# Rescheduled iteration plan for a fused attention and FFN kernel, with new column placement and wait distances for the score tiles in PSUM

A Trainium2 kernel in raw Bass, reviewed for correctness before it was run.

## The reference

~~~python
import numpy as np
import jax
import jax.numpy as jnp
def _softmax(x, axis=-1):
    return jax.nn.softmax(x, axis=axis)
def _gelu(x):
    return jax.nn.gelu(x, approximate=True)
def _silu(x):
    return jax.nn.silu(x)
def _sigmoid(x):
    return jax.nn.sigmoid(x)
def _layernorm(x, axis=-1, eps=1e-05):
    m = jnp.mean(x, axis=axis, keepdims=True)
    v = jnp.var(x, axis=axis, keepdims=True)
    return (x - m) / jnp.sqrt(v + eps)
def _scatter_add(tgt, idx, src, axis=0):
    return tgt.at[idx].add(src)
def _segment_sum(src, seg, n):
    return jax.ops.segment_sum(src, seg, n)
kernel_name = 'mk_seq_postln_d1_jaxref_r4_1cc643'
def setup_inputs(seed: int=0):
    np.random.seed(seed)
    _w = jnp.asarray
    def _L0_attn_setup():
        import jax, jax.numpy as jnp
        import numpy as np
        B, T, C = (4, 512, 256)
        H = 16
        D = C // H
        key = jax.random.key(seed)
        k1, k2, k3, k4, k5 = jax.random.split(key, 5)
        s = 0.02
        return {'x': jax.random.normal(k1, (B, T, C), dtype=jnp.float32), 'Wqkv': jax.random.normal(k2, (C, 3 * C), dtype=jnp.float32) * s, 'bqkv': jnp.zeros((3 * C,), dtype=jnp.float32), 'Wout': jax.random.normal(k3, (C, C), dtype=jnp.float32) * s, 'bout': jnp.zeros((C,), dtype=jnp.float32)}
    _L0_attn_in = _L0_attn_setup()
    def _L0_ffn_setup():
        import jax, jax.numpy as jnp
        import numpy as np
        D_IN, D_HID = (256, 1024)
        def _ternary(key, shape):
            return jax.random.randint(key, shape, -1, 2).astype(jnp.float32)
        def _tlin(x, w, s):
            return jnp.einsum('bsi,oi->bso', x, w) * s
        key = jax.random.key(seed)
        ks = jax.random.split(key, 12)
        inv = lambda fan: 1.0 / np.sqrt(fan).astype(np.float32)
        return {'x': jax.random.normal(ks[0], (4, 512, D_IN), dtype=jnp.float32), 'w1_w': _ternary(ks[1], (D_HID, D_IN)), 'w1_s': jax.random.uniform(ks[2], (D_HID,), dtype=jnp.float32) * inv(D_IN), 'w2_w': _ternary(ks[3], (D_HID, D_IN)), 'w2_s': jax.random.uniform(ks[4], (D_HID,), dtype=jnp.float32) * inv(D_IN), 'h1_w': _ternary(ks[5], (D_HID, D_HID)), 'h1_s': jax.random.uniform(ks[6], (D_HID,), dtype=jnp.float32) * inv(D_HID), 'h2_w': _ternary(ks[7], (D_HID, D_HID)), 'h2_s': jax.random.uniform(ks[8], (D_HID,), dtype=jnp.float32) * inv(D_HID), 'w3_w': _ternary(ks[9], (D_IN, D_HID)), 'w3_s': jax.random.uniform(ks[10], (D_IN,), dtype=jnp.float32) * inv(D_HID)}
    _L0_ffn_in = _L0_ffn_setup()
    _d = {'L0_attn_x': _L0_attn_in['x'], 'L0_attn_Wqkv': _L0_attn_in['Wqkv'], 'L0_attn_bqkv': _L0_attn_in['bqkv'], 'L0_attn_Wout': _L0_attn_in['Wout'], 'L0_attn_bout': _L0_attn_in['bout'], 'L0_ffn_w1_w': _L0_ffn_in['w1_w'], 'L0_ffn_w1_s': _L0_ffn_in['w1_s'], 'L0_ffn_w2_w': _L0_ffn_in['w2_w'], 'L0_ffn_w2_s': _L0_ffn_in['w2_s'], 'L0_ffn_h1_w': _L0_ffn_in['h1_w'], 'L0_ffn_h1_s': _L0_ffn_in['h1_s'], 'L0_ffn_h2_w': _L0_ffn_in['h2_w'], 'L0_ffn_h2_s': _L0_ffn_in['h2_s'], 'L0_ffn_w3_w': _L0_ffn_in['w3_w'], 'L0_ffn_w3_s': _L0_ffn_in['w3_s']}
    _x0 = _d['L0_attn_x']
    _d['L0_attn_x'] = jax.random.normal(jax.random.fold_in(jax.random.key(seed), 1), (16, 512, 256), dtype=_x0.dtype)
    del _x0
    return _d
def reference(L0_attn_x, L0_attn_Wqkv, L0_attn_bqkv, L0_attn_Wout, L0_attn_bout, L0_ffn_w1_w, L0_ffn_w1_s, L0_ffn_w2_w, L0_ffn_w2_s, L0_ffn_h1_w, L0_ffn_h1_s, L0_ffn_h2_w, L0_ffn_h2_s, L0_ffn_w3_w, L0_ffn_w3_s):
    def _L0_attn_ref(x, Wqkv, bqkv, Wout, bout):
        import jax, jax.numpy as jnp
        import numpy as np
        B, T, C = (4, 512, 256)
        H = 16
        D = C // H
        b, t, c = x.shape
        scale = D ** (-0.5)
        qkv = x @ Wqkv + bqkv
        qkv = qkv.reshape(b, t, 3, H, D)
        q = qkv[:, :, 0].transpose(0, 2, 1, 3)
        k = qkv[:, :, 1].transpose(0, 2, 1, 3)
        v = qkv[:, :, 2].transpose(0, 2, 1, 3)
        att = jnp.einsum('bhqd,bhkd->bhqk', q, k) * scale
        causal = jnp.tril(jnp.ones((t, t), dtype=bool))
        att = jnp.where(causal, att, -jnp.inf)
        att = jax.nn.softmax(att, axis=-1)
        y = jnp.einsum('bhqk,bhkd->bhqd', att, v)
        y = y.transpose(0, 2, 1, 3).reshape(b, t, c)
        return y @ Wout + bout
    def _L0_ffn_ref(x, w1_w, w1_s, w2_w, w2_s, h1_w, h1_s, h2_w, h2_s, w3_w, w3_s):
        import jax, jax.numpy as jnp
        import numpy as np
        D_IN, D_HID = (256, 1024)
        def _ternary(key, shape):
            return jax.random.randint(key, shape, -1, 2).astype(jnp.float32)
        def _tlin(x, w, s):
            return jnp.einsum('bsi,oi->bso', x, w) * s
        h = jax.nn.silu(_tlin(x, w1_w, w1_s)) * _tlin(x, w2_w, w2_s)
        h = jax.nn.gelu(_tlin(h, h1_w, h1_s), approximate=False)
        h = jax.nn.gelu(_tlin(h, h2_w, h2_s), approximate=False)
        return _tlin(h, w3_w, w3_s)
    x = L0_attn_x
    x = _layernorm(x + _L0_attn_ref(x, L0_attn_Wqkv, L0_attn_bqkv, L0_attn_Wout, L0_attn_bout), axis=-1)
    x = _layernorm(x + _L0_ffn_ref(x, L0_ffn_w1_w, L0_ffn_w1_s, L0_ffn_w2_w, L0_ffn_w2_s, L0_ffn_h1_w, L0_ffn_h1_s, L0_ffn_h2_w, L0_ffn_h2_s, L0_ffn_w3_w, L0_ffn_w3_s), axis=-1)
    return x
_drawn_inputs = setup_inputs
def setup_inputs(seed=0):
    import zlib
    import numpy as np
    out = dict(_drawn_inputs(seed))
    spreads = {'L0_attn_bqkv': (0.0, 0.1), 'L0_attn_bout': (0.0, 0.1)}
    factors = {'L0_attn_Wqkv': 4.786,
     'L0_ffn_w1_w': 8.0,
     'L0_ffn_w1_s': 8.0,
     'L0_ffn_w2_w': 8.0,
     'L0_ffn_w2_s': 8.0,
     'L0_ffn_h1_w': 8.0,
     'L0_ffn_h1_s': 8.0,
     'L0_ffn_h2_w': 8.0,
     'L0_ffn_h2_s': 8.0,
     'L0_ffn_w3_w': 8.0,
     'L0_ffn_w3_s': 8.0}
    for name, (base, spread) in spreads.items():
        noise = np.random.default_rng([zlib.crc32(name.encode()), seed]).standard_normal(out[name].shape)
        drawn = base * np.exp(spread * noise) if base else spread * noise
        out[name] = jnp.asarray(drawn.astype(out[name].dtype))
    for name, factor in factors.items():
        out[name] = (out[name] * factor).astype(out[name].dtype)
    return out
~~~

## The kernel before

This version passed the check below.

Parts that the change does not touch are left out, as marked.

~~~python
from contextlib import ExitStack
import numpy as np
import concourse.bass as bass
from concourse import mybir
F32 = mybir.dt.float32
F32R = mybir.dt.float32r
BF16 = mybir.dt.bfloat16
I32 = mybir.dt.int32
ACT = mybir.ActivationFunctionType
ALU = mybir.AluOpType
AX_X = mybir.AxisListType.X
P = 128
B, T, C = 16, 512, 256
H = 16
D = C // H
HID = 1024
SCALE = float(D) ** -0.5
EPS = 1e-5
NEG = -3.0e38
LOW_CHUNK = 2048
LOW_BITS = 0xFFF
CB = C // P
KB = HID // P
TB = T // P
HALF = T // 2
G = 4
NG = H // G
PAIRS = G // 2
PARTS = 4
SROWS = PARTS * D
NM_ROWS = 32 + G
VW = D + 1
NP_BUF = 4
MISC = 3
def plan_iteration():
    steps = []
    def add(kind, off, *args):
        steps.append((kind, off, args))
    def exps(g, between):
        e = 0
        for kt in range(TB):
            for p in range(PAIRS):
                add("exp", 0, g, kt, p)
                steps.extend(between.get(e, []))
                e += 1
            if kt:
                add("pv", 0, g, kt - 1)
    def last_pv(g):
        add("pv", 0, g, TB - 1)
        add("o_out", 0, g)
        add("stack", 0 if g + 2 < NG else 1, (g + 2) % NG)
    def hidden(layer, off, half, g, early, after):
        for j in range(KB):
            if j >= early:
                add(layer, off, half, j)
            if j == early:
                last_pv(g)
                for k in range(early):
                    add("h_act", off, layer, half, k)
                    add("h_rest", off, layer, half, k)
            if j >= early:
                add("h_act", off, layer, half, j)
                steps.extend(after.get(j, []))
                add("h_rest", off, layer, half, j)
    def maxes(off, g):
        return [("max", off, (g, t, p)) for t in reversed(range(TB)) for p in range(PAIRS)]
    def gated(off, half, at, others):
        between = {e: list(more) for e, more in others.items()}
        for e, n in at:
            between.setdefault(e, []).append(("gu", off, (half, n)))
            if n:
                between[e].append(("ffn_hi", off, (half, n - 1)))
        return between
    m = maxes(0, 1)
    add("table", 0, "Exp", 0)
    add("y", -1, 0)
    exps(0, {0: [("y", -1, (1,))], 1: [("qk", 0, (3,))], 2: [("ln1_stats", -1, ()), m[0]], 3: [("h2", -2, (1, 0))],
             4: [m[1]], 5: [("h2", -2, (1, 1))], 6: [m[2]]})
    add("table", 0, "Gelu", 1)
    hidden("h2", -2, 1, 0, 2, {2: [m[3]], 3: [m[4]], 4: [m[5]], 5: [m[6], m[7]], 6: [("neg_max", 0, (1,))]})
    add("table", 0, "Exp", 2)
    add("ffn_out", -2, 1)
    m = maxes(0, 2)
    steps.append(m[0])
    add("ln1", -1)
    add("load_xT", 1)
    exps(1, gated(-1, 0, [(3, 0), (4, 1), (4, 2), (5, 3), (5, 4), (6, 5), (6, 6), (7, 7)],
                  {1: [("x1_turn", -1, (0,))], 2: [m[1], ("x1_turn", -1, (1,))], 5: [("ln2_stats", -2, (1,))]}))
    add("load_x", 0)
    add("table", 0, "Gelu", 3)
    steps.append(m[2])
    add("ffn_hi", -1, 0, KB - 1)
    add("ln2", -2, 1)
    hidden("h1", -1, 0, 1, 0, {0: [m[3]], 1: [m[4]], 2: [m[5]], 3: [m[6], m[7]], 4: [("neg_max", 0, (2,))]})
    m = maxes(0, 3)
    add("table", 0, "Exp", 4)
    add("qk", 1, 0)
    exps(2, {0: [("h2", -1, (0, 0))], 1: [m[0]], 2: [m[1]], 3: [("h2", -1, (0, 1))], 4: [m[2]], 6: [m[3]]})
    add("table", 0, "Gelu", 5)
    hidden("h2", -1, 0, 2, 2, {2: [m[4]], 3: [m[5]], 4: [m[6], m[7]], 5: [("neg_max", 0, (3,))], 6: [("qk", 1, (1,))]})
    add("table", 0, "Exp", 6)
    add("ffn_out", -1, 0)
    m = maxes(1, 0)
    add("gu", -1, 1, 0)
    exps(3, gated(-1, 1, [(0, 1), (2, 2), (3, 3), (4, 4), (5, 5), (6, 6), (6, 7)],
                  {1: [m[0]], 2: [("ln2_stats", -1, (0,))], 5: [("ln2", -1, (0,))]}))
    add("table", 0, "Gelu", 7)
    steps.append(m[1])
    add("ffn_hi", -1, 1, KB - 1)
    add("qk", 1, 2)
    hidden("h1", -1, 1, 3, 0, {0: [m[2], ("v", 1, (0,)), ("den", 0, ())], 1: [m[3], ("v", 1, (1,))],
                               2: [m[4], ("v", 1, (2,)), ("rec_save", 0, ())],
                               3: [m[5], ("v", 1, (3,)), ("rec_load", 0, ())],
                               4: [m[6], m[7]], 5: [("neg_max", 1, (0,))], 6: [("den_turn", 0, ())]})
    return steps
STEPS = plan_iteration()
BANKED = [s for s in STEPS if s[0] in
          ("qk", "v", "gu", "h1", "h2", "ffn_out", "y", "x1_turn", "neg_max")]
def ring_banks():
    at, banks = 0, {}
    for kind, off, args in STEPS:
        n = 2 if kind == "den_turn" else 1 if (kind, off, args) in BANKED else 0
        for m in range(n):
            key = (kind, off, args + (m,)) if kind == "den_turn" else (kind, off, args)
            banks[key] = at % MISC
            at += 1
    return banks
BANKS = ring_banks()
def steps_of(i):
    return [s for s in STEPS if i is None or 0 <= i + s[1] < B]
def over(nc, base, name, shape, dt):
    return nc.alloc_sbuf_tensor_at(name, shape, dt, offset=base)
def build(nc, x, xT, w_qk, w_v, w_out, w_ffn, cols_in, b_out, s3, out):
    with ExitStack() as ctx:
        def sb(name, shape, dt=F32):
            return ctx.enter_context(nc.sbuf_tensor(name, shape, dt))
        def psum(name, shape):
            return ctx.enter_context(nc.psum_tensor(name, shape, F32))
        def sem(name):
            return ctx.enter_context(nc.semaphore(name))
        def dram(name, shape):
            return nc.dram_tensor(name, shape, F32, kind="Internal").ap()
# ... lines 143 to 147 left out
        FFN = (W1, W2, H1, H2, W3)
# ... lines 149 to 208 left out
        f_ready, y_ready, r_ready = map(sem, ("f_ready", "y_ready", "r_ready"))
        qk_hi, exp_done, tanh_done, x_hi, h_full = map(sem, ("qk_hi", "exp_done", "tanh_done", "x_hi", "h_full"))
        o_out, nm_hi_done, x1_hi, v_copied = map(sem, ("o_out", "nm_hi_done", "x1_hi", "v_copied"))
        qk_lo, m_done, nm_lo_done, gated, ffn_full, h_lo = map(sem, ("qk_lo", "m_done", "nm_lo_done", "gated", "ffn_full", "h_lo"))
        x1_lo, rc_done, o_norm, ln1, ln2 = map(sem, ("x1_lo", "rc_done", "o_norm", "ln1", "ln2"))
        mask_done, x_lo, xr_ready, ln1_pow, ln2_pow = map(sem, ("mask_done", "x_lo", "xr_ready", "ln1_pow", "ln2_pow"))
        consts, setup_v, setup_t, passed = map(sem, ("consts", "setup_v", "setup_t", "passed"))
        tables = sem("tables")
        LN1, LN2 = 7, 12
        TABLES = sum(kind == "table" for kind, _, _ in STEPS)
        N_PARAMS = 6
        SAVES = 16 * 5
        N_CONSTS = 9
        def need(eng, s, n):
            if not (isinstance(n, int) and n <= 0):
                eng.wait_ge(s, n)
        def held(eng):
            eng.sem_inc(passed, 1)
        def pipeline(eng, body):
            for i in (-1, 0, 1, 2):
                body(i, steps_of(i))
            with eng.Fori(3, B - 1) as i:
                body(i, steps_of(None))
            for i in (B - 1, B, B + 1):
                body(i, steps_of(i))
        def e_of(g, kt, p):
            return (g * TB + kt) * PAIRS + p
        HEADS = NG * TB * G
        def u_of(kind, half, j):
            return (2 * half + (kind == "h2")) * KB + j
        def e_cols(kt):
            return T - kt * P
        def m_cols(t):
            return (t + 1) * P
        block = ctx.enter_context(nc.Block())
        @block.sync
        def _(sp):
            sp.dma_start(Wqk[:], w_qk.rearrange("(c p) g n -> p c g n", p=P)).then_inc(params_in, 16)
            sp.dma_start(cols[:], cols_in).then_inc(params_in, 16)
            sp.dma_start(xTs[:], xT[0].rearrange("(c p) t -> p c t", p=P)).then_inc(xT_in, 16)
            sp.wait_ge(osb_set, 2)
            for g in range(NG):
                sp.dma_start(qk_d[g, :, PARTS - 1], Osb[:]).then_inc(const_rows, 16)
            sp.dma_start(Wv[:], w_v.rearrange("(c p) n -> p c n", p=P)).then_inc(params_in, 16)
            sp.dma_start(Wout[:], w_out.rearrange("(c p) n -> p c n", p=P)).then_inc(params_in, 16)
            sp.dma_start(b_tot[:], b_out.rearrange("(a n) -> a n", a=1).broadcast_to([P, C])).then_inc(params_in, 16)
            sp.dma_start(s3b[:], s3.rearrange("(a n) -> a n", a=1).broadcast_to([P, C])).then_inc(params_in, 16)
            def move(i, steps):
                for kind, off, a in steps:
                    b = i + off
                    if kind == "load_xT" and not (isinstance(b, int) and b == 0):
                        sp.wait_ge(qk_ready, b * NG)
                        held(sp)
                        sp.dma_start(xTs[:], xT[bass.ds(b, 1)].rearrange("a (c p) t -> p (a c) t", p=P)).then_inc(xT_in, 16)
                    elif kind == "load_x":
                        if isinstance(b, int) and b == 0:
                            sp.wait_ge(raw_in, 16 * len(FFN))
                            for w, r in zip(FFN, raw):
                                sp.dma_start(w[:].bitcast(F32), r.rearrange("(k p) n -> p k n", p=P)).then_inc(weights_in, 16)
                        need(sp, ln1, b * LN1)
                        held(sp)
                        sp.dma_start(xr[:], x[bass.ds(b, 1)].rearrange("a (t p) c -> p (a t) c", p=P)).then_inc(x_in, 16)
                    elif kind == "qk":
                        g, = a
                        sp.wait_ge(qk_lo, b * NG + g + 1)
                        for part, src, rows in ((0, c_hi, slice(0, P)), (1, c_hi, slice(0, G * D)), (1, c_lo, slice(G * D, P)),
                                                (2, c_lo, slice(0, G * D)), (2, c_hi, slice(G * D, P))):
                            sp.dma_start(qk_d[g, rows, part], src[rows].bitcast(F32)).then_inc(qk_saved, 16)
                    elif kind == "stack":
                        g, = a
# ... lines 279 to 285 left out
                        for dst, qk in ((Qs, 0), (Ks, 1)):
                            rows = qk_d[g, qk * G * D:(qk + 1) * G * D].rearrange("(p s d) r n -> (s d r) p n", p=PAIRS, s=2)
                            sp.dma_start(dst[:, slot].bitcast(F32), rows).then_inc(stack_in[slot], 16)
                    elif kind == "neg_max":
                        g, = a
# ... lines 291 to 295 left out
                    elif kind == "o_out":
# ... lines 297 to 302 left out
                        for j in range(G):
                            at = 64 * (g % 2) + D * j
                            sp.dma_start(Oc[at:at + D, g // 2], Osb[32 * j:32 * j + D]).then_inc(o_moved, 16)
                        sp.dma_start(den_d[g * G:(g + 1) * G], Osb[D:P:32, :]).then_inc(o_moved, 16)
                    elif kind == "den":
# ... lines 308 to 329 left out
        def _(pool):
            nc.gpsimd.memset(ident[:], 0.0).then_inc(consts, 1)
            nc.gpsimd.memset(mask[:], 0.0).then_inc(consts, 1)
            nc.gpsimd.memset(sel[:], 1.0).then_inc(consts, 1)
            nc.gpsimd.memset(minus_half[:], -0.5).then_inc(consts, 1)
# ... lines 335 to 345 left out
            def work(i, steps):
                for kind, off, a in steps:
                    b = i + off
                    if kind == "exp":
                        g, kt, p = a
                        e = e_of(g, kt, p)
                        pool.wait_ge(exp_done, b * HEADS + 2 * e + 2)
                        held(pool)
                        tri_p = probs[:, e % NP_BUF, :, 0:P]
                        nc.gpsimd.affine_select(out=tri_p, in_=tri_p, compare_op=ALU.is_ge, fill=0.0, base=0,
                                                pattern=[[0, 2], [1, P]], channel_multiplier=-1).then_inc(mask_done, 1)
                    elif kind == "ffn_hi":
                        half, j = a
                        pool.wait_ge(x_hi, b * (2 * KB) + half * KB + j + 1)
                        nc.gpsimd.tensor_tensor(Xlo[:, j], full_g[:, j % 2], Xhi[:, j].bitcast(F32),
                                                ALU.subtract).then_inc(x_lo, 1)
                    elif kind == "load_x":
                        if isinstance(b, int) and b == 0:
                            pool.wait_ge(setup_v, 4)
# ... lines 365 to 367 left out
                        add_b.then_inc(xr_ready, 1)
                    elif kind == "ln1_stats":
                        pool.wait_ge(ln1, b * LN1 + 6)
                        nc.gpsimd.tensor_tensor(rs1[:], rs1[:], minus_half[:], ALU.pow).then_inc(ln1_pow, 1)
                    elif kind == "ln2":
                        half, = a
                        pool.wait_ge(ln2, b * LN2 + 6 * half + 5)
                        nc.gpsimd.tensor_tensor(rs2[:], rs2[:], minus_half[:, 0:2], ALU.pow).then_inc(ln2_pow, 1)
            pipeline(pool, work)
        @block.scalar
        def _(act):
            act.wait_ge(consts, 5)
            act.wait_ge(params_in, 16 * N_PARAMS)
            for w, r in zip(w_ffn, raw):
                act.dma_start(r, w).then_inc(raw_in, 16)
            def work(i, steps):
                for kind, off, a in steps:
                    b = i + off
                    if kind == "exp":
                        g, kt, p = a
                        e, n = e_of(g, kt, p), e_cols(kt)
                        need(act, pv_done, b * (NG * TB) + g * TB + kt - 1)
                        for s in range(2):
                            act.wait_ge(e_ready, b * HEADS + 2 * e + s + 1)
                            nc.scalar.activation(probs[:, e % NP_BUF, s, 0:n], pS[:, s, 0:n], ACT.Exp,
                                                 scale=SCALE).then_inc(exp_done, 1)
                    elif kind == "neg_max":
                        g, = a
                        act.wait_ge(nt_ready, b * NG + g + 1)
                        need(act, nm_in, (b * NG + g) * 64)
                        nc.scalar.activation(nm[:], ring[0:NM_ROWS, BANKS[kind, off, a]], ACT.Identity,
                                             scale=-1.0).then_inc(nm_hi_done, 1)
                    elif kind == "qk":
                        g, = a
                        act.wait_ge(qk_ready, b * NG + g + 1)
                        need(act, qk_saved, (b * NG + g) * SAVES)
                        need(act, ffn_full, (b - 2) * (2 * KB) + KB if g < 2 else (b - 1) * (2 * KB))
                        nc.scalar.activation(c_hi[:], ring[:, BANKS[kind, off, a]], ACT.Identity,
                                             bias=bqk_c[:, g:g + 1]).then_inc(qk_hi, 1)
                    elif kind == "v":
                        kt, = a
                        act.wait_ge(v_ready, b * TB + kt + 1)
                        need(act, pv_done, b * (NG * TB))
                        if isinstance(b, int) and b == 0:
                            act.wait_ge(consts, N_CONSTS)
                        nc.scalar.activation(
                            Vo[:, kt, :, 0:D], ring[:, BANKS[kind, off, a], 0:C].rearrange("p (h d) -> p h d", d=D),
                            ACT.Copy).then_inc(v_copied, 1)
                    elif kind == "o_out":
                        g, = a
                        act.wait_ge(pv_done, b * (NG * TB) + (g + 1) * TB)
                        need(act, o_moved, (b * NG + g) * 80)
                        if g == 0:
                            need(act, r_ready, b * CB)
                        nc.scalar.activation(Osb[:], pO[:], ACT.Copy).then_inc(o_out, 1)
                    elif kind == "x1_turn":
                        c, = a
                        act.wait_ge(xt_ready, b * CB + c + 1)
                        need(act, gu_ready, b * (2 * KB))
                        nc.scalar.activation(x1Thi[:, c], ring[:, BANKS[kind, off, a]], ACT.Copy).then_inc(x1_hi, 1)
                    elif kind == "gu":
# ... lines 429 to 432 left out
                        if j == 0:
                            groups = (b + 2) * NG + 2 * half
                            act.wait_ge(qk_saved, (min(groups, B * NG) if isinstance(b, int) else groups) * SAVES)
                        nc.scalar.activation(th[:, j % 2], ring[:, BANKS[kind, off, a], 0:HALF], ACT.Tanh,
                                             scale=s1_c[:, j:j + 1]).then_inc(tanh_done, 1)
# ... lines 438 to 442 left out
                    elif kind == "table":
                        name, n = a
                        need(act, tables, b * TABLES + n)
                        nc.scalar.activation(loaded[:], ones_c[0:1],
                                             ACT.Exp if name == "Exp" else ACT.Gelu).then_inc(tables, 1)
                    elif kind == "h_act":
                        kind, half, j = a
# ... lines 450 to 457 left out
                        nc.scalar.activation(hi, src, ACT.Gelu, scale=sc)
                        nc.scalar.activation(full_h[:, u % 2], src, ACT.Gelu, scale=sc).then_inc(h_full, 1)
            pipeline(act, work)
        @block.vector
        def _(dve):
# ... lines 463 to 474 left out
            dve.wait_ge(setup_t, 1)
            nc.vector.tensor_tensor(b_tot[:], pM[:, 0, 0:C], b_tot[:], ALU.add).then_inc(setup_v, 1)
            def weight_bits():
                nc.vector.memset(low[:], 0).then_inc(setup_v, 1)
                dve.wait_ge(setup_v, 5)
                dve.wait_ge(weights_in, 16 * len(FFN))
                done = 5
                for w in FFN:
                    words = w[:].bitcast(I32).rearrange("p k n -> p (k n)")
                    for at in range(0, words.shape[1], LOW_CHUNK):
                        nc.vector.scalar_tensor_tensor(out=low[:], in0=words[:, at:at + LOW_CHUNK], scalar=LOW_BITS,
                                                       in1=low[:], op0=ALU.bitwise_and,
                                                       op1=ALU.bitwise_or).then_inc(setup_v, 1)
                        done += 1
                        dve.wait_ge(setup_v, done)
                nc.vector.tensor_reduce(lowmax[:], low[:], AX_X, ALU.max).then_inc(setup_v, 1)
                dve.wait_ge(setup_t, 2)
                nc.vector.tensor_copy(flag[:], pM[0:1, 0, 0:1]).then_inc(setup_v, 1)
            def work(i, steps):
                for kind, off, a in steps:
                    b = i + off
                    if kind == "max":
                        g, t, p = a
                        n = m_cols(t)
                        nth = b * HEADS + (g * TB + TB - 1 - t) * G + 2 * p
                        need(dve, nt_ready, b * NG + g)
                        for s in range(2):
                            dve.wait_ge(m_ready, nth + s + 1)
                            held(dve)
                            nc.vector.tensor_tensor_reduce(
                                pM[:, s, 0:n], pM[:, s, 0:n], mask[:, T - n:T], 1.0, NEG, ALU.add, ALU.max,
                                mx[:, t, 2 * p + s:2 * p + s + 1]).then_inc(m_done, 1)
                    elif kind == "neg_max":
                        g, = a
                        dve.wait_ge(nm_hi_done, b * NG + g + 1)
                        nc.vector.scalar_tensor_tensor(
                            out=nm[32:NM_ROWS], in0=ring[32:NM_ROWS, BANKS[kind, off, a]], scalar=-1.0,
                            in1=nm[32:NM_ROWS].bitcast(F32),
                            op0=ALU.mult, op1=ALU.subtract).then_inc(nm_lo_done, 1)
                    elif kind == "qk":
                        g, = a
                        dve.wait_ge(qk_hi, b * NG + g + 1)
                        nc.vector.scalar_tensor_tensor(
                            out=c_lo[:], in0=ring[:, BANKS[kind, off, a]], scalar=bqk_c[:, g:g + 1],
                            in1=c_hi[:].bitcast(F32), op0=ALU.add, op1=ALU.subtract).then_inc(qk_lo, 1)
                    elif kind == "x1_turn":
                        c, = a
                        dve.wait_ge(x1_hi, b * CB + c + 1)
                        nc.vector.tensor_tensor(x1Tlo[:, c], ring[:, BANKS[kind, off, a]], x1Thi[:, c].bitcast(F32),
                                                ALU.subtract).then_inc(x1_lo, 1)
                    elif kind == "gu":
                        half, j = a
# ... lines 527 to 529 left out
                        nc.vector.scalar_tensor_tensor(out=th[:, j % 2], in0=th[:, j % 2], scalar=1.0, in1=up,
                                                       op0=ALU.add, op1=ALU.mult).then_inc(gated, 1)
                        dve.wait_ge(gated, n + 1)
                        need(dve, x_lo, n - 1)
                        nc.vector.scalar_tensor_tensor(out=full_g[:, j % 2], in0=gate,
                                                       scalar=s2_c[:, j:j + 1], in1=th[:, j % 2],
                                                       op0=ALU.mult, op1=ALU.mult).then_inc(ffn_full, 1)
                    elif kind == "h_rest":
                        layer, half, j = a
                        u = u_of(layer, half, j)
                        dve.wait_ge(h_full, b * 32 + u + 1)
                        hi, lo = (Yhi[:, j], Ylo[:, j]) if layer == "h1" else (Xhi[:, j], Xlo[:, j])
# ... lines 542 to 551 left out
                    elif kind == "y":
# ... lines 553 to 556 left out
                        nc.vector.tensor_tensor(rows, ring[:, BANKS[kind, off, a]].rearrange("p (t c) -> p t c", c=C),
                                                rows, ALU.add).then_inc(ln1, 1)
                        dve.wait_ge(ln1, b * LN1 + 2 * half + 1)
                        for t in (2 * half, 2 * half + 1):
                            st = nc.vector.bn_stats(st1[:, t], xr[:, t])
                        st.then_inc(ln1, 1)
                    elif kind == "ln1_stats":
                        dve.wait_ge(ln1, b * LN1 + 4)
                        held(dve)
                        for t in range(TB):
                            mv = nc.vector.bn_aggr(mv1[:, t], st1[:, t])
                        mv.then_inc(ln1, 1)
                        dve.wait_ge(ln1, b * LN1 + 5)
                        nc.vector.tensor_scalar(rs1[:], mv1[:, :, 1], EPS, None, ALU.add).then_inc(ln1, 1)
                    elif kind == "ln1":
                        dve.wait_ge(ln1_pow, b + 1)
                        need(dve, xt_ready, b * CB)
                        need(dve, ln2, (b - 1) * LN2 + 8)
                        for t in range(TB):
                            row = nc.vector.tensor_scalar(x1[:, t], xr[:, t], mv1[:, t, 0:1], rs1[:, t:t + 1],
                                                          ALU.subtract, ALU.mult)
                        row.then_inc(ln1, 1)
                    elif kind == "ffn_out":
                        half, = a
# ... lines 581 to 586 left out
                        scaled.then_inc(ln2, 1)
                        dve.wait_ge(ln2, at + 1)
                        nc.vector.tensor_tensor(z[:], z[:], x1[:, 2 * half:2 * half + 2], ALU.add).then_inc(ln2, 1)
                    elif kind == "ln2_stats":
                        half, = a
                        at = b * LN2 + 6 * half
                        dve.wait_ge(ln2, at + 2)
                        for t in range(2):
                            st = nc.vector.bn_stats(st2[:, t], z[:, t])
                        st.then_inc(ln2, 1)
                        dve.wait_ge(ln2, at + 3)
                        held(dve)
                        for t in range(2):
                            mv = nc.vector.bn_aggr(mv2[:, t], st2[:, t])
                        mv.then_inc(ln2, 1)
                        dve.wait_ge(ln2, at + 4)
                        nc.vector.tensor_scalar(rs2[:], mv2[:, :, 1], EPS, None, ALU.add).then_inc(ln2, 1)
                    elif kind == "ln2":
# ... lines 605 to 616 left out
            for i in (B - 1, B, B + 1):
                work(i, steps_of(i))
        @block.tensor
        def _(pe):
            RELEASE = {
                "qk": lambda g: (qk_lo, NG, g + 1),
                "v": lambda kt: (v_copied, TB, kt + 1),
                "gu": lambda half, j: (ffn_full, 2 * KB, half * KB + j + 1),
                "h1": lambda half, j: (h_full, 32, u_of("h1", half, j) + 1),
                "h2": lambda half, j: (h_full, 32, u_of("h2", half, j) + 1),
                "ffn_out": lambda half: (ln2, LN2, 6 * half + 1),
                "y": lambda half: (ln1, LN1, 2 * half + 1),
                "x1_turn": lambda c: (x1_lo, CB, c + 1),
                "neg_max": lambda g: (nm_lo_done, NG, g + 1),
                "den_turn": lambda m: (o_norm, CB, m + 1),
            }
            def iteration(i, steps, taken, general):
                def bank(kind, off, a):
                    n = BANKS[kind, off, a]
                    if n in taken:
                        last, last_off, last_a = taken[n]
                        s, per, nth = RELEASE[last](*last_a)
                        pe.wait_ge(s, (i + last_off) * per + nth)
                    taken[n] = (kind, off, a)
                    return ring[:, n]
                def parts(w, act):
                    return (w.bitcast(F32), act.bitcast(F32)) if general else (w, act)
                for kind, off, a in steps:
                    b = i + off
                    if kind == "exp":
                        g, kt, p = a
                        n, slot = e_cols(kt), g % 2
                        if kt == 0 and p == 0:
                            pe.wait_ge(nm_in, (b * NG + g + 1) * 64)
                        for s in range(2):
                            need(pe, exp_done, b * HEADS + 2 * e_of(g, kt, p) + s - 1)
                            rows = slice(SROWS * s, SROWS * (s + 1))
                            nc.tensor.matmul(pS[:, s, 0:n], Ks[rows, slot, p, kt * P:(kt + 1) * P],
                                             Qs[rows, slot, p, kt * P:T], start=True, stop=True).then_inc(e_ready, 1)
                    elif kind == "max":
                        g, t, p = a
                        n, slot = m_cols(t), g % 2
                        nth = b * HEADS + (g * TB + TB - 1 - t) * G + 2 * p
                        if t == TB - 1 and p == 0:
                            pe.wait_ge(stack_in[slot], (b * 2 + g // 2 + 1) * 32)
                        for s in range(2):
                            need(pe, m_done, nth + s - 1)
                            rows = slice(SROWS * s, SROWS * (s + 1))
                            nc.tensor.matmul(pM[:, s, 0:n], Qs[rows, slot, p, t * P:(t + 1) * P],
                                             Ks[rows, slot, p, 0:n], start=True, stop=True).then_inc(m_ready, 1)
                    elif kind == "neg_max":
                        g, = a
                        pe.wait_ge(m_done, b * HEADS + (g + 1) * TB * G)
                        to = bank(kind, off, a)
                        for t in range(TB):
                            for at in (0, 32):
                                mm = nc.tensor.matmul(to[at:at + G, t * P:(t + 1) * P], mx[:, t], ident[:],
                                                      start=True, stop=True)
                        mm.then_inc(nt_ready, 1)
                    elif kind == "pv":
                        g, kt = a
                        n = e_cols(kt)
                        if kt == 0:
                            if g == 0:
                                pe.wait_ge(v_copied, (b + 1) * TB)
                            need(pe, o_out, b * NG + g)
                        pe.wait_ge(mask_done, b * (NG * TB * PAIRS) + e_of(g, kt, PAIRS - 1) + 1)
                        for p in range(PAIRS):
                            for s in range(2):
                                j = 2 * p + s
                                mm = nc.tensor.matmul(pO[32 * j:32 * j + VW, kt * P:T], Vo[:, kt, G * g + j],
                                                      probs[:, e_of(g, kt, p) % NP_BUF, s, 0:n],
                                                      start=(kt == 0), stop=(kt == TB - 1))
                        mm.then_inc(pv_done, 1)
                    elif kind == "qk":
                        g, = a
                        pe.wait_ge(xT_in, (b + 1) * 16)
                        to = bank(kind, off, a)
                        for c in range(CB):
                            mm = nc.tensor.matmul(to, Wqk[:, c, g], xTs[:, c], start=(c == 0), stop=(c == CB - 1))
                        mm.then_inc(qk_ready, 1)
                    elif kind == "v":
# ... lines 699 to 704 left out
                    elif kind == "den_turn":
                        pe.wait_ge(rec_in, (b + 1) * 16)
                        for m in range(CB):
                            to = bank(kind, off, (m,))
                            nc.tensor.matmul(to, sel[:, m], Osb[0:H], start=True, stop=True).then_inc(r_ready, 1)
                    elif kind == "y":
                        half, = a
                        pe.wait_ge(o_norm, (b + 1) * CB)
                        to = bank(kind, off, a)
                        for t in range(2):
# ... lines 715 to 719 left out
                    elif kind == "x1_turn":
                        c, = a
                        pe.wait_ge(ln1, (b + 1) * LN1)
                        to = bank(kind, off, a)
                        for t in range(TB):
                            mm = nc.tensor.transpose(to[:, t * P:(t + 1) * P], x1[:, t, c * P:(c + 1) * P], ident[:])
                        mm.then_inc(xt_ready, 1)
                    elif kind == "gu":
                        half, j = a
                        pe.wait_ge(x1_lo, (b + 1) * CB)
                        tok = slice(half * HALF, (half + 1) * HALF)
                        to = bank(kind, off, a)
# ... lines 732 to 739 left out
                    elif kind in ("h1", "h2"):
# ... lines 741 to 744 left out
                        for k in range(KB):
                            if j == 0 and k in (0, KB - 1):
                                pe.wait_ge(s, n - (k == 0))
                            for m, X in enumerate(src):
                                w, x_part = parts(W[:, k, j * P:(j + 1) * P], X[:, k])
# ... lines 750 to 752 left out
                    elif kind == "ffn_out":
                        half, = a
                        to = bank(kind, off, a)
                        for t in range(2):
                            tok = slice(t * P, (t + 1) * P)
                            for k in range(KB):
                                if t == 0 and k in (0, KB - 1):
                                    pe.wait_ge(h_lo, b * 32 + half * 16 + 2 * KB - (k == 0))
                                for m, X in enumerate((Xhi, Xlo)):
                                    w, x_part = parts(W3[:, k], X[:, k, tok])
# ... lines 763 to 767 left out
            def ffn_iterations(taken, general):
# ... lines 769 to 772 left out
                for i in (B - 1, B, B + 1):
                    iteration(i, steps_of(i), taken, general)
            pe.wait_ge(params_in, 16 * N_PARAMS)
            pe.wait_ge(setup_v, 3)
            for c in range(CB):
                mm = nc.tensor.matmul(pM[:, 0, 0:C], full_g[:, c, 0:P], Wout[:, c], start=(c == 0), stop=(c == CB - 1))
            mm.then_inc(setup_t, 1)
            pe.wait_ge(setup_v, 4)
            taken = {}
            for i in (-1, 0):
                iteration(i, steps_of(i), taken, False)
            chunks = sum(w.shape[1] * w.shape[2] // LOW_CHUNK for w in FFN)
            pe.wait_ge(setup_v, 5 + chunks + 1)
            nc.tensor.matmul(pM[0:1, 0, 0:1], lowmax[:], ones_c[:], start=True, stop=True).then_inc(setup_t, 1)
            pe.wait_ge(setup_v, 5 + chunks + 2)
            has_low_bits = pe.value_load(flag[0:1, 0:1], min_val=0, max_val=1 << 20)
            with pe.If(has_low_bits > 0):
# ... lines 790 to 792 left out
def kernel(**inputs):
# ... lines 794 to 818 left out
    args = {n: nc.dram_tensor(f"in_{n}", v.shape, F32, kind="ExternalInput").ap() for n, v in arrays.items()}
    out = nc.dram_tensor("out_0", (B, T, C), F32, kind="ExternalOutput").ap()
# ... lines 821 to 825 left out
~~~

## The change

The change shortens stalls in the software-pipelined iteration. It issues the first early `h_act` before the last `pv`, moves `den_turn` to the start of the next iteration, and spreads `y`, `x1_turn`, `gu`, `load_x` and the table loads over better slots. It also gives the narrow score tiles (256 and 128 columns) two places inside each bank of `pS` and `pM`, chosen by `half_bank`. TensorE can then compute the second head pair while ScalarE or VectorE still works on the first, without using more PSUM.

~~~diff
--- before.py
+++ after.py
@@ -53,11 +53,14 @@
         for j in range(KB):
             if j >= early:
                 add(layer, off, half, j)
             if j == early:
+                if early:
+                    add("h_act", off, layer, half, 0)
                 last_pv(g)
                 for k in range(early):
-                    add("h_act", off, layer, half, k)
+                    if k:
+                        add("h_act", off, layer, half, k)
                     add("h_rest", off, layer, half, k)
             if j >= early:
                 add("h_act", off, layer, half, j)
                 steps.extend(after.get(j, []))
@@ -72,27 +75,27 @@
                 between[e].append(("ffn_hi", off, (half, n - 1)))
         return between
     m = maxes(0, 1)
     add("table", 0, "Exp", 0)
-    add("y", -1, 0)
-    exps(0, {0: [("y", -1, (1,))], 1: [("qk", 0, (3,))], 2: [("ln1_stats", -1, ()), m[0]], 3: [("h2", -2, (1, 0))],
-             4: [m[1]], 5: [("h2", -2, (1, 1))], 6: [m[2]]})
+    add("den_turn", -1)
+    exps(0, {0: [("y", -1, (0,))], 1: [("y", -1, (1,)), ("qk", 0, (3,))], 2: [("ln1_stats", -1, ()), m[0]], 3: [("h2", -2, (1, 0))],
+             4: [m[1]], 5: [("h2", -2, (1, 1))], 6: [m[2]], 7: [m[3]]})
     add("table", 0, "Gelu", 1)
-    hidden("h2", -2, 1, 0, 2, {2: [m[3]], 3: [m[4]], 4: [m[5]], 5: [m[6], m[7]], 6: [("neg_max", 0, (1,))]})
+    hidden("h2", -2, 1, 0, 2, {2: [m[4]], 3: [m[5]], 4: [m[6], m[7]], 5: [("neg_max", 0, (1,))]})
     add("table", 0, "Exp", 2)
     add("ffn_out", -2, 1)
     m = maxes(0, 2)
+    add("ln1", -1)
     steps.append(m[0])
-    add("ln1", -1)
     add("load_xT", 1)
-    exps(1, gated(-1, 0, [(3, 0), (4, 1), (4, 2), (5, 3), (5, 4), (6, 5), (6, 6), (7, 7)],
-                  {1: [("x1_turn", -1, (0,))], 2: [m[1], ("x1_turn", -1, (1,))], 5: [("ln2_stats", -2, (1,))]}))
-    add("load_x", 0)
-    add("table", 0, "Gelu", 3)
+    exps(1, gated(-1, 0, [(3, 0), (4, 1), (5, 2), (5, 3), (6, 4), (6, 5), (7, 6), (7, 7)],
+                  {2: [("x1_turn", -1, (0,))], 3: [("x1_turn", -1, (1,)), m[1]], 4: [("ln2_stats", -2, (1,))]}))
     steps.append(m[2])
     add("ffn_hi", -1, 0, KB - 1)
+    add("table", 0, "Gelu", 3)
     add("ln2", -2, 1)
-    hidden("h1", -1, 0, 1, 0, {0: [m[3]], 1: [m[4]], 2: [m[5]], 3: [m[6], m[7]], 4: [("neg_max", 0, (2,))]})
+    hidden("h1", -1, 0, 1, 0, {0: [m[3]], 1: [m[4]], 2: [m[5], ("load_x", 0, ())], 3: [m[6], m[7]],
+                               4: [("neg_max", 0, (2,))]})
     m = maxes(0, 3)
     add("table", 0, "Exp", 4)
     add("qk", 1, 0)
     exps(2, {0: [("h2", -1, (0, 0))], 1: [m[0]], 2: [m[1]], 3: [("h2", -1, (0, 1))], 4: [m[2]], 6: [m[3]]})
@@ -103,16 +106,15 @@
     m = maxes(1, 0)
     add("gu", -1, 1, 0)
     exps(3, gated(-1, 1, [(0, 1), (2, 2), (3, 3), (4, 4), (5, 5), (6, 6), (6, 7)],
                   {1: [m[0]], 2: [("ln2_stats", -1, (0,))], 5: [("ln2", -1, (0,))]}))
-    add("table", 0, "Gelu", 7)
     steps.append(m[1])
     add("ffn_hi", -1, 1, KB - 1)
+    add("table", 0, "Gelu", 7)
     add("qk", 1, 2)
     hidden("h1", -1, 1, 3, 0, {0: [m[2], ("v", 1, (0,)), ("den", 0, ())], 1: [m[3], ("v", 1, (1,))],
-                               2: [m[4], ("v", 1, (2,)), ("rec_save", 0, ())],
-                               3: [m[5], ("v", 1, (3,)), ("rec_load", 0, ())],
-                               4: [m[6], m[7]], 5: [("neg_max", 1, (0,))], 6: [("den_turn", 0, ())]})
+                               2: [m[4], ("v", 1, (2,))], 3: [m[5], ("v", 1, (3,)), ("rec_save", 0, ())],
+                               4: [m[6], m[7]], 5: [("neg_max", 1, (0,)), ("rec_load", 0, ())]})
     return steps
 STEPS = plan_iteration()
 BANKED = [s for s in STEPS if s[0] in
           ("qk", "v", "gu", "h1", "h2", "ffn_out", "y", "x1_turn", "neg_max")]
@@ -237,8 +239,12 @@
         def u_of(kind, half, j):
             return (2 * half + (kind == "h2")) * KB + j
         def e_cols(kt):
             return T - kt * P
+        def half_bank(n, p):
+            if 2 * n > T:
+                return 0, 2
+            return (n if p else 0), (4 if p or 4 * n <= T else 2)
         def m_cols(t):
             return (t + 1) * P
         block = ctx.enter_context(nc.Block())
         @block.sync
@@ -386,11 +392,12 @@
                     if kind == "exp":
                         g, kt, p = a
                         e, n = e_of(g, kt, p), e_cols(kt)
                         need(act, pv_done, b * (NG * TB) + g * TB + kt - 1)
+                        at, _ = half_bank(n, p)
                         for s in range(2):
                             act.wait_ge(e_ready, b * HEADS + 2 * e + s + 1)
-                            nc.scalar.activation(probs[:, e % NP_BUF, s, 0:n], pS[:, s, 0:n], ACT.Exp,
+                            nc.scalar.activation(probs[:, e % NP_BUF, s, 0:n], pS[:, s, at:at + n], ACT.Exp,
                                                  scale=SCALE).then_inc(exp_done, 1)
                     elif kind == "neg_max":
                         g, = a
                         act.wait_ge(nt_ready, b * NG + g + 1)
@@ -497,13 +504,14 @@
                         g, t, p = a
                         n = m_cols(t)
                         nth = b * HEADS + (g * TB + TB - 1 - t) * G + 2 * p
                         need(dve, nt_ready, b * NG + g)
+                        at, _ = half_bank(n, p)
                         for s in range(2):
                             dve.wait_ge(m_ready, nth + s + 1)
                             held(dve)
                             nc.vector.tensor_tensor_reduce(
-                                pM[:, s, 0:n], pM[:, s, 0:n], mask[:, T - n:T], 1.0, NEG, ALU.add, ALU.max,
+                                pM[:, s, at:at + n], pM[:, s, at:at + n], mask[:, T - n:T], 1.0, NEG, ALU.add, ALU.max,
                                 mx[:, t, 2 * p + s:2 * p + s + 1]).then_inc(m_done, 1)
                     elif kind == "neg_max":
                         g, = a
                         dve.wait_ge(nm_hi_done, b * NG + g + 1)
@@ -647,23 +655,25 @@
                         g, kt, p = a
                         n, slot = e_cols(kt), g % 2
                         if kt == 0 and p == 0:
                             pe.wait_ge(nm_in, (b * NG + g + 1) * 64)
+                        at, back = half_bank(n, p)
                         for s in range(2):
-                            need(pe, exp_done, b * HEADS + 2 * e_of(g, kt, p) + s - 1)
+                            need(pe, exp_done, b * HEADS + 2 * e_of(g, kt, p) + s + 1 - back)
                             rows = slice(SROWS * s, SROWS * (s + 1))
-                            nc.tensor.matmul(pS[:, s, 0:n], Ks[rows, slot, p, kt * P:(kt + 1) * P],
+                            nc.tensor.matmul(pS[:, s, at:at + n], Ks[rows, slot, p, kt * P:(kt + 1) * P],
                                              Qs[rows, slot, p, kt * P:T], start=True, stop=True).then_inc(e_ready, 1)
                     elif kind == "max":
                         g, t, p = a
                         n, slot = m_cols(t), g % 2
                         nth = b * HEADS + (g * TB + TB - 1 - t) * G + 2 * p
                         if t == TB - 1 and p == 0:
                             pe.wait_ge(stack_in[slot], (b * 2 + g // 2 + 1) * 32)
+                        at, back = half_bank(n, p)
                         for s in range(2):
-                            need(pe, m_done, nth + s - 1)
+                            need(pe, m_done, nth + s + 1 - back)
                             rows = slice(SROWS * s, SROWS * (s + 1))
-                            nc.tensor.matmul(pM[:, s, 0:n], Qs[rows, slot, p, t * P:(t + 1) * P],
+                            nc.tensor.matmul(pM[:, s, at:at + n], Qs[rows, slot, p, t * P:(t + 1) * P],
                                              Ks[rows, slot, p, 0:n], start=True, stop=True).then_inc(m_ready, 1)
                     elif kind == "neg_max":
                         g, = a
                         pe.wait_ge(m_done, b * HEADS + (g + 1) * TB * G)
~~~

## The check

The check is the build for the chip, then a run in the instruction-level simulator with its race detector on. The run must end, and the outputs must be finite and agree with the reference within bounds. The ways it can end:

A. it passes
B. a data race: two accesses to the same memory (SBUF, PSUM or DRAM) that nothing orders, a PSUM bank conflict among them
C. a semaphore race: a wait that different increments can meet, or an increment or clear that is not ordered with a wait and can change what the wait sees
D. deadlock or hang: instructions wait on each other for ever, whether the build finds the cycle, the simulator stops, or the run times out
E. NaN or inf turns up in an output or on the way
F. wrong values: finite, but they differ from the reference by more than the check allows
G. a read of memory that was never written or still holds another tile's data, or an access out of bounds
H. the build refuses the kernel: no space, an operand or instruction that the hardware rules do not allow, or a check of the builder such as low-precision accumulation
I. the chip stops the program with an error

## The review, before the run

**Score banks `pS` and `pM` (highest risk).** Each `s` of `pS[:, s, ...]` spans 512 fp32 columns, which is one 2 KiB bank. TensorE writes it, ScalarE reads it, and `need(pe, exp_done, b * HEADS + 2 * e_of(g, kt, p) + s + 1 - back)` orders reuse.

Column ranges for e = 0..7 of one group:
- e0 to e3 (n = 512, 512, 384, 384): `at` 0, `back` 2.
- e4 (n = 256): columns 0:256, `back` 2, so it waits for e3.
- e5: columns 256:512, `back` 4, so it also waits only for e3.
- e6 (n = 128): columns 0:128, `back` 4, waits for e4.
- e7: columns 128:256, `back` 4, waits for e5.
- The next group's e0 has `back` 2 and waits for e7.

No bytes overlap, and every reused column has been read. At byte level this is correct.

At bank level it is not ordered. When TensorE writes e5, s = 0 into bank 0, its wait covers only the exp of e3. The exp of e4, s = 0 reads the same bank on the same 128 partitions, and nothing orders the two. The pairs e5/e6 and e6/e7 have the same gap.

`pM` has it too, with VectorE both reading and writing in place through `tensor_tensor_reduce(pM[:, s, at:at + n], pM[:, s, at:at + n], ...)`. The first case comes at i = -1, where `maxes(1, 0)` runs for b = 0. There m[4] uses 0:256 and m[5] uses 256:512. The wait for m[5] is met once m[3] is done, and only `v` kt = 2 stands between them on TensorE.

The Trainium skill's "PSUM — Partial Sum Buffer" page says two engines in one bank and 32-partition quadrant collide even at disjoint columns, and that software must guard by bank. The old `s - 1` waits did exactly that. In the code shown, the other PSUM tiles also release a bank only after its last reader.

**Written bits.** Each score matmul has `start=True, stop=True`. Clearing the bits of the other half loses no partial sum.

**Ring banks.** The plan makes 68 allocations per iteration, as before. `den_turn` takes banks 0 and 1, y takes 2 and 0, and qk 3 takes 1. The early h2 tiles take 2 and 0, and h2 j=2 takes 1. No allocation lands on an early h2 bank before its `h_act`. For half 0 the early tiles hold 2 and 0, and j=2 takes bank 1 after qk(1,0) is released. Across the wrap, `den_turn` follows h1 j=6 and j=7, both already released.

**`den_turn` at offset -1.** `rec_load` is in the previous iteration, and `pe.wait_ge(rec_in, (b + 1) * 16)` matches it. `Osb` is protected by `need(act, r_ready, b * CB)` at `o_out` g = 0, which comes later in the plan. y waits for `o_norm` at `(b + 1) * CB`. The tail iterations still reach b = 15.

**Early `h_act`.** h2 j=0 has been issued and the Gelu table step precedes it. Its `full_h` slot was last used by h1 j=6, which is finished by then.

**`ln1`, `load_x`, `gu`.** `ln1` still follows `ffn_out` -2, which supplies `ln2` count `(b - 1) * LN2 + 8`. `load_x` still follows `ln1` and precedes the next y. Each `ffn_hi` n-1 still follows gu n, so the `x_lo` waits are met. `qk_saved` before gu and `ffn_full` before qk keep their order.

**Hang, semaphores, build.** Every changed wait points to an earlier step of the common plan. The changed counters each have one producing engine and only rise. Table numbers stay 0 to 7. Slices stay within 512 columns, and dtypes do not change.

**Numerics.** The arithmetic and the masks are the same; only placement changes.

Least trusted: `back = 4` in `half_bank`, which lets TensorE into a bank another engine is still using. The remaining doubt is whether the detector judges PSUM by bank or by bytes.

A 0.22, B 0.68, C 0.02, D 0.03, E 0.01, F 0.01, G 0.01, H 0.01, I 0.01.

Forecast: B.

## The result

The version failed with a data race.

~~~text
PsumBankConflict: PSUM bank conflict (core 0): DVE READ(pM) and the earlier PE WRITE(pM) both use PSUM bank 2, partitions 0-31, and nothing orders them: the earlier instruction is PE instruction #25 and engine DVE is only synchronized with PE instructions through #21. Two engines may not access one 2048-byte PSUM bank within the same 32-partition quadrant at the same time, reads included and whether or not their bytes overlap (here partitions 0-127 on PE and 0-127 on DVE): the bank is one single-ported RAM per partition and the hardware does not arbitrate. On trn2 the NEFF runs to completion and NRT reports TRAINIUM_NC_ERROR_TYPE_PSUM_COLLISION (NRT_EXEC_COMPLETED_WITH_ERR, code 1004), a colliding read can return corrupted data and a colliding Activation or DVE write is mostly dropped; measured for every pairing of a PE write, an Activation read or write and a DVE read or write in one block, clean across quadrants and across banks. Order the two with a semaphore wait, or put them on different banks. (neuron-cc's scheduler fences such pairs, in a pass concourse does not run; Tile serializes the accesses to each PSUM bank.)
Prior Instruction I-6904 :  PE Matmult wait:S[m_done]>=7 out=[dt.float32@pM_set+256:[[1024, 128], [1, 256]]] in=[dt.float32r@Ks_set+512:[[2048, 64], [1, 256]], dt.float32r@Qs_set+640:[[2048, 64], [1, 128]]] start_tensor_calc=True stop_tensor_calc=True tile_size=(64, 128) tile_position=(0, 0)  update:S[m_ready]++1
Current Instruction I-4270 : DVE TENSOR_TENSOR_REDUCE_ADD_MAX out=[dt.float32@pM_set:[[1024, 128], [1, 256]], dt.float32@mx_set+4:[[16, 128], [1, 1]]] in=[dt.float32@pM_set:[[1024, 128], [1, 256]], dt.bfloat16@mask_set+256:[[512, 128], [1, 256]], -300000000000000000000000000000000000000, 1] isa_opcode=174 verify=True op_name=TENSOR_TENSOR_REDUCE_ADD_MAX rd1_en=True subdim=0 shape=CustomDveShape.TTSS imm2=0.0 row=1 perf_max=0 stateful=False 
~~~

## The repair

A later version passed the same check. Against the failing version:

~~~diff
--- before.py
+++ after.py
@@ -234,22 +234,18 @@
             for i in (B - 1, B, B + 1):
                 body(i, steps_of(i))
         def e_of(g, kt, p):
             return (g * TB + kt) * PAIRS + p
         HEADS = NG * TB * G
         def u_of(kind, half, j):
             return (2 * half + (kind == "h2")) * KB + j
         def e_cols(kt):
             return T - kt * P
-        def half_bank(n, p):
-            if 2 * n > T:
-                return 0, 2
-            return (n if p else 0), (4 if p or 4 * n <= T else 2)
         def m_cols(t):
             return (t + 1) * P
         block = ctx.enter_context(nc.Block())
         @block.sync
         def _(sp):
             sp.dma_start(Wqk[:], w_qk.rearrange("(c p) g n -> p c g n", p=P)).then_inc(params_in, 16)
             sp.dma_start(cols[:], cols_in).then_inc(params_in, 16)
             sp.dma_start(xTs[:], xT[0].rearrange("(c p) t -> p c t", p=P)).then_inc(xT_in, 16)
             sp.wait_ge(osb_set, 2)
@@ -387,22 +383,21 @@
             for w, r in zip(w_ffn, raw):
                 act.dma_start(r, w).then_inc(raw_in, 16)
             def work(i, steps):
                 for kind, off, a in steps:
                     b = i + off
                     if kind == "exp":
                         g, kt, p = a
                         e, n = e_of(g, kt, p), e_cols(kt)
                         need(act, pv_done, b * (NG * TB) + g * TB + kt - 1)
-                        at, _ = half_bank(n, p)
                         for s in range(2):
                             act.wait_ge(e_ready, b * HEADS + 2 * e + s + 1)
-                            nc.scalar.activation(probs[:, e % NP_BUF, s, 0:n], pS[:, s, at:at + n], ACT.Exp,
+                            nc.scalar.activation(probs[:, e % NP_BUF, s, 0:n], pS[:, s, 0:n], ACT.Exp,
                                                  scale=SCALE).then_inc(exp_done, 1)
                     elif kind == "neg_max":
                         g, = a
                         act.wait_ge(nt_ready, b * NG + g + 1)
                         need(act, nm_in, (b * NG + g) * 64)
                         nc.scalar.activation(nm[:], ring[0:NM_ROWS, BANKS[kind, off, a]], ACT.Identity,
                                              scale=-1.0).then_inc(nm_hi_done, 1)
                     elif kind == "qk":
                         g, = a
@@ -499,24 +494,23 @@
                 nc.vector.tensor_copy(flag[:], pM[0:1, 0, 0:1]).then_inc(setup_v, 1)
             def work(i, steps):
                 for kind, off, a in steps:
                     b = i + off
                     if kind == "max":
                         g, t, p = a
                         n = m_cols(t)
                         nth = b * HEADS + (g * TB + TB - 1 - t) * G + 2 * p
                         need(dve, nt_ready, b * NG + g)
-                        at, _ = half_bank(n, p)
                         for s in range(2):
                             dve.wait_ge(m_ready, nth + s + 1)
                             held(dve)
                             nc.vector.tensor_tensor_reduce(
-                                pM[:, s, at:at + n], pM[:, s, at:at + n], mask[:, T - n:T], 1.0, NEG, ALU.add, ALU.max,
+                                pM[:, s, 0:n], pM[:, s, 0:n], mask[:, T - n:T], 1.0, NEG, ALU.add, ALU.max,
                                 mx[:, t, 2 * p + s:2 * p + s + 1]).then_inc(m_done, 1)
                     elif kind == "neg_max":
                         g, = a
                         dve.wait_ge(nm_hi_done, b * NG + g + 1)
                         nc.vector.scalar_tensor_tensor(
                             out=nm[32:NM_ROWS], in0=ring[32:NM_ROWS, BANKS[kind, off, a]], scalar=-1.0,
                             in1=nm[32:NM_ROWS].bitcast(F32),
                             op0=ALU.mult, op1=ALU.subtract).then_inc(nm_lo_done, 1)
                     elif kind == "qk":
@@ -650,35 +644,33 @@
                 def parts(w, act):
                     return (w.bitcast(F32), act.bitcast(F32)) if general else (w, act)
                 for kind, off, a in steps:
                     b = i + off
                     if kind == "exp":
                         g, kt, p = a
                         n, slot = e_cols(kt), g % 2
                         if kt == 0 and p == 0:
                             pe.wait_ge(nm_in, (b * NG + g + 1) * 64)
-                        at, back = half_bank(n, p)
                         for s in range(2):
-                            need(pe, exp_done, b * HEADS + 2 * e_of(g, kt, p) + s + 1 - back)
+                            need(pe, exp_done, b * HEADS + 2 * e_of(g, kt, p) + s - 1)
                             rows = slice(SROWS * s, SROWS * (s + 1))
-                            nc.tensor.matmul(pS[:, s, at:at + n], Ks[rows, slot, p, kt * P:(kt + 1) * P],
+                            nc.tensor.matmul(pS[:, s, 0:n], Ks[rows, slot, p, kt * P:(kt + 1) * P],
                                              Qs[rows, slot, p, kt * P:T], start=True, stop=True).then_inc(e_ready, 1)
                     elif kind == "max":
                         g, t, p = a
                         n, slot = m_cols(t), g % 2
                         nth = b * HEADS + (g * TB + TB - 1 - t) * G + 2 * p
                         if t == TB - 1 and p == 0:
                             pe.wait_ge(stack_in[slot], (b * 2 + g // 2 + 1) * 32)
-                        at, back = half_bank(n, p)
                         for s in range(2):
-                            need(pe, m_done, nth + s + 1 - back)
+                            need(pe, m_done, nth + s - 1)
                             rows = slice(SROWS * s, SROWS * (s + 1))
-                            nc.tensor.matmul(pM[:, s, at:at + n], Qs[rows, slot, p, t * P:(t + 1) * P],
+                            nc.tensor.matmul(pM[:, s, 0:n], Qs[rows, slot, p, t * P:(t + 1) * P],
                                              Ks[rows, slot, p, 0:n], start=True, stop=True).then_inc(m_ready, 1)
                     elif kind == "neg_max":
                         g, = a
                         pe.wait_ge(m_done, b * HEADS + (g + 1) * TB * G)
                         to = bank(kind, off, a)
                         for t in range(TB):
                             for at in (0, 32):
                                 mm = nc.tensor.matmul(to[at:at + G, t * P:(t + 1) * P], mx[:, t], ident[:],
                                                       start=True, stop=True)
~~~

## Which parts matter

Each of these was run through the same check:

- only the part of the repair at lines 396 to 399 (from `at, _ = half_bank(n, p)`) of the failing version: failed with a data race, as before
- only the part of the repair at lines 513 to 513 (from `pM[:, s, at:at + n], pM[:, s, at:at + n], mask[:, T - n:T], 1.0, NEG, `) of the failing version: failed with a data race, as before
- only the part of the repair at lines 659 to 663 (from `at, back = half_bank(n, p)`) of the failing version: failed with a data race, as before
- only the part of the repair at lines 671 to 675 (from `at, back = half_bank(n, p)`) of the failing version: failed with a data race ("PsumBankConflict: PSUM bank conflict (core 0): Activation READ(pS) and the earlier PE WRITE(pS) both use PSUM bank 0, partitions 0-31, and nothing orders them: the earlier instruction is PE instruction #61 and engine Activation is only synchronized with PE instructions through #57. Two engines may not access one 2048-byte PSUM bank within the same 32-partition quadrant at the same time, reads included and whether or not their bytes overlap (here partitions 0-127 on PE and 0-127 on Activation): the bank is one single-ported RAM per partition and the hardw")
- the repair without its part at lines 243 to 246 (from `def half_bank(n, p):`) of the failing version: passed the check

## Why

**The fault.** `half_bank` gives narrow score tiles two column places in the same PSUM bank and lets TensorE run further ahead. `return (n if p else 0), (4 if p or 4 * n <= T else 2)` returns `back` 4 for three of the eight tiles of a group: the second 256-wide tile and both 128-wide ones. TensorE then waits with `need(pe, m_done, nth + s + 1 - back)`. With `back` 4, that wait covers the tile two earlier with the same `s`. The tile just before it sits in the same bank, may still be in use, and is not covered.

**The message, counted out.**
- The PE instruction writes `pM_set+256`, width 256, from `Qs_set+640`. That is s = 0, p = 1, t = 1.
- Its wait value is 64b + (4g + 2)·4 + 2 + 0 + 1 − 4 = 64b + 16g + 7. The message shows 7, so b = 0 and g = 0. `maxes(1, 0)` has offset 1, so this is trip i = −1.
- The DVE instruction uses `pM_set` columns 0:256 and writes `mx_set+4`. That is s = 0, p = 0, t = 1, with nth = 8. It waits for `m_ready` 9 and raises `m_done` to 9.
- `m_done` 7 is met when the reduce of t = 2, p = 1, s = 0 ends. Nothing makes the matmul wait for 9, and the reduce's wait for `m_ready` 9 does not reach the later matmul.

So both may be in PSUM bank 2 on partitions 0-127 at once, in disjoint columns. The tool counts banks, "whether or not their bytes overlap".

**The repair.** It returns the waits to `nth + s - 1` and `... + s - 1`. For the matmul above this is 10 + 0 − 1 = 9, exactly the reduce that raced. Each score matmul again waits for the last user of its own bank, so the order is real and the check is not merely silenced. The columns go back to `0:n` on all three engines.

**What the runs of parts decide.**
- Restoring only lines 671 to 675 (TensorE's `max`) moves the failure to `pS`, bank 0, Activation against PE. The `exp` path therefore has its own fault of the same kind.
- Restoring only 659 to 663 (TensorE's `exp`) fails as before, because `pM` is untouched.
- Restoring only 396 to 399 or only 513 fails as before. Those lines change which columns ScalarE and VectorE use, and no wait.
- Leaving the `half_bank` definition in place, unused, passes. Deleting it is tidying.

Lines 396 to 399 and 513 still belong to the repair. Without them the readers would take columns 256:512 or 128:256 while TensorE writes `0:n`. Whether that would show as wrong values was not run.

**What has nothing to do with it.** The whole rescheduling stays in the passing version, including `den_turn` at offset −1, the early `h_act`, and the moved `y`, `ln1`, `x1_turn`, `gu`, `load_x` and table steps.

**Not settled.** Each TensorE part of the repair restores wait and columns together, so no run separates them. A version that keeps `at` and sets `back` to 2 everywhere should also pass, since it gives the old wait values (not run). It would also give up the overlap inside a bank.

## On a chip

Yes, whenever the two accesses really overlap in time: the Trainium skill's "PSUM — Partial Sum Buffer" page says a TensorE write and a VectorE or ScalarE access in one bank and quadrant collide even at disjoint columns, with status 1004, mostly wrong data for the reader, and mostly dropped writes where ScalarE or VectorE is the writer. Here a corrupted read could put wrong maxima in `mx` or wrong exponentials in `probs`. No chip run of this kernel is shown.

## The review in hindsight

The review was right in both letter and place. The deciding step came after it had found the byte ranges safe, when it asked the question again per bank: "When TensorE writes e5, s = 0 into bank 0, its wait covers only the exp of e3."

It then predicted the first failing pair, m[4] against m[5] of `maxes(1, 0)` at i = -1. The wait value 7 in the tool text confirms it. It also named the `pS` fault, which the run of lines 671 to 675 alone brought out. Its clearance of the ring banks, `den_turn`, the early `h_act` and the moved steps holds, since all of these stay in the passing version.

The doubt it left open, "whether the detector judges PSUM by bank or by bytes", is answered by the message: by bank.

## What to carry to other kernels

When a change places two tiles in different columns of one PSUM bank, check order by bank and 32-partition quadrant, because disjoint bytes do not make two engines safe there. For every loosened wait distance, put in numbers and name the last instruction it covers, then ask whether another engine can still be reading or writing any part of that bank. To overlap a matmul with the reader of the previous tile, use a different bank or a different quadrant, and check the waits for the earlier users of that place as well. If one helper serves several paths, check each path: here `pM` failed first and `pS` had the same fault behind it.
